# Causal and plain attention with an iterated coupled feed-forward, sixteen sequences

A Trainium2 kernel in raw Bass, and a series of changes to it. Each change is traced through the code, then its result is given.

The kernel keeps all sixteen sequences in SBUF as `X` and writes every engine's instruction stream by hand, with semaphores as the only order between engines inside a block. In `attention`, Vector takes the layer-norm moments and Pool applies them; PE turns the rows and makes queries, keys and values, and Activation and Vector split queries and keys into high and low parts. For each head PE computes the scores twice, once for Vector's row maxima and once, transposed and with the maximum folded in as an extra row, for Activation's exponentials. PE then multiplies by the values, Vector divides by the sums, and the projection is added back to `X`; these steps are pipelined over batches and four head groups, and the eight PSUM banks are shared out by use. `feed_forward` normalises chunks of 512 tokens, runs six coupling steps through a small network, and stores `X` when `out` is given.

## The inputs

The reference program's inputs, by name, type and shape:

~~~text
L0_attn_a_x: float32 [16, 256, 128]
L0_attn_a_w_qkv: float32 [384, 128]
L0_attn_a_w_out: float32 [128, 128]
L0_attn_b_ln_gamma: float32 [128]
L0_attn_b_ln_beta: float32 [128]
L0_attn_b_W_qkv: float32 [128, 384]
L0_attn_b_b_qkv: float32 [384]
L0_attn_b_W_proj: float32 [128, 128]
L0_attn_b_b_proj: float32 [128]
L0_ffn_cn_w1: float32 [128, 128]
L0_ffn_cn_b1: float32 [128]
L0_ffn_cn_w2: float32 [128, 64]
L0_ffn_cn_b2: float32 [64]
L0_ffn_cn_w3: float32 [64, 32]
L0_ffn_cn_b3: float32 [32]
L0_ffn_cn_w4: float32 [32, 1]
L0_ffn_cn_b4: float32 [1]
L0_ffn_gc_w1: float32 [128, 64]
L0_ffn_gc_b1: float32 [64]
L0_ffn_gc_w2: float32 [64, 32]
L0_ffn_gc_b2: float32 [32]
L0_ffn_gc_w3: float32 [32, 1]
L0_ffn_gc_b3: float32 [1]
L0_ffn_adaptive_range: float32 [1]
~~~

## The kernel

This version passes the check below. Parts that the changes do not touch are left out, as marked.

~~~python
from contextlib import ExitStack
import numpy as np
import concourse.bass as bass
from concourse import mybir
from concourse.alu_op_type import AluOpType as ALU
ACT = mybir.ActivationFunctionType
F32 = mybir.dt.float32
F32R = mybir.dt.float32r
BF16 = mybir.dt.bfloat16
AX = mybir.AxisListType.X
NB, T, D = 16, 256, 128
P = 128
NT = NB * T // P
H, DH = 16, 8
G, HG = 4, 4
GW = HG * DH
SL = 3 * GW
VB = 48
EPS = 1e-5
NEG = -1e30
CH = 512
NCH = NB * T // CH
CYCLES = 3
def wait(eng, sem, value):
    if isinstance(value, int) and value <= 0:
        return
    eng.wait_ge(sem, value)
# ... lines 28 to 35 left out
def build(nc, x, w_qkv, w_out, ln_gamma, ln_beta, W_qkv, b_qkv, W_proj, b_proj,
          cn_w1, cn_b1, cn_w2, cn_b2, cn_w3, cn_b3, cn_w4, cn_b4,
          gc_w1, gc_b1, gc_w2, gc_b2, gc_w3, gc_b3, adaptive_range, out):
    with ExitStack() as ctx:
        def sb(name, shape, dt=F32):
            return ctx.enter_context(nc.sbuf_tensor(name, shape, dt))
        S = {}
# ... lines 43 to 87 left out
def setup(nc, S, x, w_qkv, w_out, ln_gamma, ln_beta, W_qkv, b_qkv, W_proj, b_proj,
          cn_w1, cn_b1, cn_w2, cn_b2, cn_w3, cn_b3, cn_w4, cn_b4,
          gc_w1, gc_b1, gc_w2, gc_b2, gc_w3, gc_b3, adaptive_range):
    with ExitStack() as ctx:
        wa = ctx.enter_context(nc.sbuf_tensor("set_wa", [P, 3, D], F32))
        woa = ctx.enter_context(nc.sbuf_tensor("set_woa", [P, D], F32))
        woap = ctx.enter_context(nc.sbuf_tensor("woap", [P, D], F32))
        wb = ctx.enter_context(nc.sbuf_tensor("set_wb", [P, 3 * D], F32))
        band = ctx.enter_context(nc.sbuf_tensor("band", [P, HG, 4], F32))
        mask = ctx.enter_context(nc.sbuf_tensor("mask", [P, 2, P], F32))
        pickf = ctx.enter_context(nc.sbuf_tensor("pickf", [P, 4, P], F32))
        blocks = ctx.enter_context(nc.sbuf_tensor("blocks", [P, 4, GW], F32))
        ps = ctx.enter_context(nc.psum_tensor("ps_setup", [P, 2, 512], F32))
        def sem(name):
            return ctx.enter_context(nc.semaphore("set_" + name))
# ... lines 103 to 107 left out
        X = S["X"]
# ... lines 109 to 134 left out
        NLOAD = len(loads) + len(after_zero)
        @block.sync
        def _(sp):
            for n in range(4):
                sp.dma_start(X[:, 8 * n:8 * n + 8, :], tiles[:, 8 * n:8 * n + 8, :]).then_inc(x_in, 16)
            for dst, src in loads[::2]:
                sp.dma_start(dst, src).then_inc(w_in, 16)
            sp.wait_ge(zeroed, 1)
            for dst, src in after_zero:
                sp.dma_start(dst, src).then_inc(w_in, 16)
            sp.wait_ge(x_in, 64)
        @block.scalar
        def _(act):
            for dst, src in loads[1::2]:
                act.dma_start(dst, src).then_inc(w_in, 16)
        @block.gpsimd
        def _(pool):
            g = nc.gpsimd
            g.memset(S["w3"][:], 0.0).then_inc(zeroed, 1)
            g.memset(S["ident"][:], 0.0)
            g.memset(mask[:], 0.0)
            g.memset(band[:], 1.0)
            g.memset(S["max_row"][:], 0.0)
            g.memset(pickf[:], 0.0)
            g.memset(blocks[:], 1.0)
            g.memset(S["minus_half"][:], -0.5)
            g.memset(S["twist"][:], 0.0).then_inc(zeroed, 1)
            pool.wait_ge(zeroed, 2)
            g.affine_select(out=S["ident"][:], in_=S["ident"][:], compare_op=ALU.not_equal, fill=1.0,
                            base=0, pattern=[[-1, P]], channel_multiplier=1)
            g.affine_select(out=mask[:, 0, :], in_=mask[:, 0, :], compare_op=ALU.is_ge, fill=NEG,
                            base=0, pattern=[[-1, P]], channel_multiplier=1)
            g.affine_select(out=mask[:, 1, :], in_=mask[:, 1, :], compare_op=ALU.is_ge, fill=NEG,
                            base=0, pattern=[[1, P]], channel_multiplier=-1)
            g.affine_select(out=S["max_row"][:], in_=S["max_row"][:], compare_op=ALU.not_equal, fill=1.0,
                            base=-SL, pattern=[[-DH, HG]], channel_multiplier=1)
            g.affine_select(out=pickf[:], in_=pickf[:], compare_op=ALU.not_equal, fill=1.0,
                            base=0, pattern=[[-32, 4], [0, P]], channel_multiplier=1)
            for c0, shift, sign in ((0, 64, 1.0), (32, 64, -1.0), (64, -64, -1.0), (96, -64, 1.0)):
                g.affine_select(out=S["twist"][:, c0:c0 + 32], in_=S["twist"][:, c0:c0 + 32],
                                compare_op=ALU.not_equal, fill=sign, base=-(c0 + shift),
                                pattern=[[-1, 32]], channel_multiplier=1)
            g.affine_select(out=band[:], in_=band[:], compare_op=ALU.is_ge, fill=0.0,
                            base=0, pattern=[[-DH, HG], [-GW, 4]], channel_multiplier=1)
            g.affine_select(out=blocks[:], in_=blocks[:], compare_op=ALU.is_ge, fill=0.0,
                            base=0, pattern=[[-GW, 4], [0, GW]], channel_multiplier=1).then_inc(shaped, 1)
            pool.wait_ge(shaped, 1)
            g.affine_select(out=band[:], in_=band[:], compare_op=ALU.is_ge, fill=0.0,
                            base=DH - 1, pattern=[[DH, HG], [GW, 4]], channel_multiplier=-1)
            g.affine_select(out=blocks[:], in_=blocks[:], compare_op=ALU.is_ge, fill=0.0,
                            base=GW - 1, pattern=[[GW, 4], [0, GW]], channel_multiplier=-1).then_inc(shaped, 1)
        def slots(v):
            return v.rearrange("p (g r) -> p g r", r=GW).unsqueeze(2).broadcast_to([v.shape[0], G, 3, GW])
        @block.vector
        def _(dve):
            v = nc.vector
            dve.wait_ge(w_in, 16 * NLOAD)
            dve.wait_ge(shaped, 2)
            for n in range(2):
                last = v.tensor_copy(woap[:, 64 * n:64 * n + 64].rearrange("p (i w d) -> p i w d", i=HG, w=2),
                                     woa[:, 64 * n:64 * n + 64].rearrange("p (w i d) -> p i w d", w=2, i=HG))
            last.then_inc(permuted, 1)
            v.tensor_reduce(S["head_rows"][:], band[:], AX, ALU.add)
            v.tensor_copy(S["ident_h"][:], S["ident"][:])
            v.tensor_copy(S["causal_qk"][:], mask[:, 0, :].unsqueeze(1).broadcast_to([P, 2, P]))
            v.tensor_copy(S["causal_kq"][:], mask[:, 1, :].unsqueeze(1).broadcast_to([P, 2, P]))
            v.tensor_copy(S["pick"][:], pickf[:])
            v.tensor_scalar(S["w4"][:], blocks[:].rearrange("p j c -> p (j c)"), S["w4c"][:], None, ALU.mult)
            v.tensor_copy(S["g3"][:], S["g3c"][:].broadcast_to([D // 4, P]))
            v.tensor_scalar(S["ar3"][:], S["ar"][:], 0.3, None, ALU.mult)
            v.tensor_scalar(S["ar7"][:], S["ar"][:], 0.7, None, ALU.mult)
            v.tensor_scalar(S["cb4"][:], S["cb4"][:], 0.5, None, ALU.mult)
            v.tensor_scalar(S["gb3"][:], S["gb3"][:], 0.5, None, ALU.mult)
            for n in range(2):
                v.tensor_copy(S["wqkb"][:, n, :, :].rearrange("p g (s r) -> p g s r", s=3), slots(wb[:, n * D:(n + 1) * D]))
            v.tensor_copy(S["wvb"][:].rearrange("p (w n r) -> p w n r", w=2, n=2),
                          wb[:, 2 * D:3 * D].rearrange("p (n w r) -> p w n r", n=2, w=2))
            dve.wait_ge(turned, 1)
            for n in range(2):
                v.tensor_copy(S["wqka"][:, n, :, :].rearrange("p g (s r) -> p g s r", s=3), slots(ps[:, 0, n * D:(n + 1) * D]))
            v.tensor_copy(S["wva"][:].rearrange("p (w n r) -> p w n r", w=2, n=2),
                          ps[:, 0, 2 * D:3 * D].rearrange("p (n w r) -> p w n r", n=2, w=2))
            v.tensor_copy(S["woa"][:], ps[:, 1, 0:D]).then_inc(made, 1)
            dve.wait_ge(made, 1)
        @block.tensor
        def _(pe):
            pe.wait_ge(w_in, 16 * NLOAD)
            pe.wait_ge(shaped, 2)
            for n in range(3):
                nc.tensor.transpose(ps[:, 0, n * D:(n + 1) * D], wa[:, n, :], S["ident"][:])
            pe.wait_ge(permuted, 1)
            nc.tensor.transpose(ps[:, 1, 0:D], woap[:], S["ident"][:]).then_inc(turned, 1)
def attention(nc, S, ph):
    causal = ph == "a"
    scale = float(np.float32(1) / np.sqrt(DH).astype(np.float32)) if causal else float(DH ** -0.5)
    PW = 384 if causal else 512
    X, ident = S["X"], S["ident"]
    wqk, wv, wo = S["wqk" + ph], S["wv" + ph], S["wo" + ph]
    with ExitStack() as ctx:
        def sb(name, shape, dt=F32):
            return ctx.enter_context(nc.sbuf_tensor(name + "_" + ph, shape, dt))
        def sem(name):
            return ctx.enter_context(nc.semaphore(name + "_" + ph))
# ... lines 238 to 246 left out
        km = sb("km", [P, G, HG, T], F32R)
        vx = sb("vx", [P, 2, 2, 2 * HG * VB])
        rmax = sb("rmax", [P, 2, HG, 3])
        mw = sb("mw", [P, 2, 2, P])
        probs = sb("probs", [P, 2, HG, 512])
        os_ = sb("os", [P, 2 * T])
        rec = sb("rec", [P, 4 * 2 * HG])
        y = sb("y", [P, 2, D])
        yT = sb("yT", [P, T])
        ps = ctx.enter_context(nc.psum_tensor("ps_" + ph, [P, 8, 512], F32))
        ST = [ps[:, n, :] for n in range(2)]
        MX = [ps[:, 2 + n, :] for n in range(2)]
        O, GEN, TR, TAIL = (ps[:, n, :] for n in range(4, 8))
        xt, vg, gen, mt, mx, st, pv, ot, yt, pj = (sem(n) for n in (
            "xt_b", "vg_b", "gen_u", "mt_u", "mx_h", "st_h", "pv_u", "ot_b", "yt_b", "pj_b"))
        mrow, hi, kmr2, ex, osb, xnt, ytc = (sem(n) for n in ("mrow_u", "hi_u", "km2_u", "ex_h", "osb_b", "xnt_b", "ytc_b"))
        lo, red, mr, yn, res, vxr, lnr = (sem(n) for n in (
            "lo_u", "red_h", "mr_u", "yn_b", "res_b", "vx_b", "ln_b"))
        ln_step, max_step, rec_step = sem("ln_step"), sem("max_step"), sem("rec_step")
        vepsr, xn0r = sem("veps_n"), sem("xn0_b")
        filled, rsq, kmr = sem("filled"), sem("rsqrt_n"), sem("km_u")
        NORMS = 1 if causal else 2
        REC_STEPS = 1 if causal else 2
        block = ctx.enter_context(nc.Block())
        @block.gpsimd
        def _(pool):
            nc.gpsimd.memset(mw[:], 0.0)
            nc.gpsimd.memset(vx[:], 0.0).then_inc(filled, 1)
            pool.wait_ge(filled, 1)
            for w in range(2):
                ones = vx[:].rearrange("p a t (n e) -> p (a t n) e", e=VB)[:, :, 32 * w + DH:32 * w + DH + 1]
                last = nc.gpsimd.memset(ones, 1.0)
            last.then_inc(filled, 1)
            def norm(b, k):
                n, final = NORMS * b + k, k == NORMS - 1
                pool.wait_ge(vepsr, n + 1)
                nc.gpsimd.tensor_tensor(rstd[:], veps[:], S["minus_half"][:, 0:2], ALU.pow)
                src = xn0[:] if k else X[:, bass.ds(2 * b, 2), :]
                mean = mv[:, :, 0].unsqueeze(2).broadcast_to([P, 2, D])
                nc.gpsimd.tensor_tensor(centred[:], src, mean, ALU.subtract).then_inc(rsq, 1)
                pool.wait_ge(rsq, n + 1)
                if final:
                    wait(pool, xt, b)
                nc.gpsimd.tensor_tensor((xn if final else xn0)[:], centred[:], rstd[:].unsqueeze(2).broadcast_to([P, 2, D]),
                                        ALU.mult).then_inc(lnr if final else xn0r, 1)
            def mask_k(b, g):
                pool.wait_ge(lo, 4 * b + g + 1)
                nc.gpsimd.tensor_tensor(km[0:SL, g, 0:2, :], qk[0:SL, g, 1, :].bitcast(F32).unsqueeze(1).broadcast_to([SL, 2, T]),
                                        S["head_rows"][0:SL, 0:2].unsqueeze(2).broadcast_to([SL, 2, T]),
                                        ALU.mult).then_inc(kmr, 1)
            def add_bias(b):
                pool.wait_ge(res, b + 1)
                t = X[:, bass.ds(2 * b, 2), :]
                nc.gpsimd.tensor_tensor(t, t, S["bproj"][:].unsqueeze(1).broadcast_to([P, 2, D]), ALU.add)
            def batch(b, par, behind, ahead):
                for g in range(G):
                    b3, g3 = b + (g + 3) // G, (g + 3) % G
                    if ahead or g < 1:
                        mask_k(b3, g3)
                    if ahead == 2 and g >= G - 1 - NORMS and g < G - 1:
                        norm(b + 2, g - (G - 1 - NORMS))
                    if behind == 2 and g == 0 and not causal:
                        add_bias(b - 2)
            for k in range(NORMS):
                norm(0, k)
            for g in range(3):
                mask_k(0, g)
            for k in range(NORMS):
                norm(1, k)
            over_batches(pool, batch)
            if not causal:
                add_bias(NB - 2)
                add_bias(NB - 1)
        @block.tensor
        def _(pe):
            t_ = nc.tensor
            def diagonal(bank):
                return bank.rearrange("p (n a k) -> p n a k", n=2, a=2)[:, :, 0, :]
            def turn_x(b):
                wait(pe, lnr, b + 1)
                wait(pe, res, b - 2)
                wait(pe, vxr, b)
                for t in range(2):
                    last = t_.transpose(TAIL[:, t * P:(t + 1) * P], xn[:, t, :], ident[:])
                last.then_inc(xt, 1)
            def make_v(b, par):
                wait(pe, xnt, b + 1)
                wait(pe, ytc, b - 1)
                for t in range(2):
                    last = t_.matmul(TAIL[:, t * P:(t + 1) * P], xnT[:, par, t * P:(t + 1) * P], wv[:], start=True, stop=True)
                last.then_inc(vg, 1)
            def make_qk(b, par, g):
                u = 4 * b + g
                if g == 0:
                    wait(pe, xnt, b + 1)
                wait(pe, lo, u)
                for n in range(2):
                    last = t_.matmul(GEN[0:SL, n * T:(n + 1) * T], wqk[:, n, g, :], xnT[:, par, :], start=True, stop=True)
                last.then_inc(gen, 1)
            def scores_for_max(b, g, heads):
                u = 4 * b + g
                for i in heads:
                    h = 4 * u + i
                    if i == 0:
                        wait(pe, kmr, u + 1)
                    if i == 2:
                        wait(pe, kmr2, u + 1)
                    wait(pe, red, h - 1)
                    m, kh = MX[i % 2], km[0:SL, g, i, :]
                    if causal:
                        t_.matmul(m[:, 0:P], qk[0:SL, g, 0, 0:P], kh[:, 0:P], start=True, stop=True)
                        t_.matmul(m[:, P:3 * P], qk[0:SL, g, 0, P:T], kh, start=False, stop=True, skip_group_check=True)
                        last = t_.matmul(diagonal(m), S["ident_h"][:], S["causal_qk"][:], start=False, stop=True,
                                         skip_group_check=True)
                    else:
                        for t in range(2):
                            last = t_.matmul(m[:, t * T:(t + 1) * T], qk[0:SL, g, 0, t * P:(t + 1) * P], kh,
                                             start=True, stop=True)
                    last.then_inc(mx, 1)
            def turn_max(b, g):
                u = 4 * b + g
                wait(pe, mr, u + 1)
                wait(pe, mrow, u)
                for t in range(2):
                    last = t_.transpose(TR[:, t * P:(t + 1) * P], mw[:, g % 2, t, :], ident[:])
                last.then_inc(mt, 1)
            def scores(b, g, i):
                h = 16 * b + 4 * g + i
                if i == 0:
                    wait(pe, mrow, 4 * b + g + 1)
                wait(pe, ex, h - 1)
                s, q = ST[i % 2], qk[:, g, 0, :]
                if causal:
                    t_.matmul(s[:, T:3 * P], km[:, g, i, P:T], q[:, P:T], start=True, stop=True)
                    t_.matmul(s[:, 0:T], km[:, g, i, 0:P], q, start=False, stop=True, skip_group_check=True)
                    last = t_.matmul(diagonal(s), S["ident_h"][:], S["causal_kq"][:], start=False, stop=True,
                                     skip_group_check=True)
                else:
                    for c in range(2):
                        last = t_.matmul(s[:, c * T:(c + 1) * T], km[:, g, i, c * P:(c + 1) * P], q, start=True, stop=True)
                last.then_inc(st, 1)
            def times_v(b, par, g):
                if g == 0:
                    wait(pe, osb, b)
                    wait(pe, vxr, b + 1)
                wait(pe, ex, 16 * b + 4 * g + 4)
                w, n = g % 2, g // 2
                for c in range(2):
                    for i in range(HG):
                        skip = P if causal and c else 0
                        col = (n * HG + i) * VB + 16 * w
                        last = t_.matmul(O[32 * i:32 * i + 32, n * T + skip:(n + 1) * T], vx[:, par, c, col:col + 32],
                                         probs[:, g % 2, i, c * T:(c + 1) * T - skip], start=(g == 0 and c == 0),
                                         stop=(g == G - 1 and c == 1), skip_group_check=True)
                last.then_inc(pv, 1)
            def turn_o(b, has_x):
                wait(pe, osb, b + 1)
                wait(pe, res, b)
                if has_x:
                    pe.wait_ge(xnt, b + 3)
                for t in range(2):
                    for n in range(2):
                        last = t_.transpose(TAIL[:, (2 * t + n) * P:(2 * t + n + 1) * P],
                                            os_[:, n * T + t * P:n * T + (t + 1) * P], ident[:])
                last.then_inc(ot, 1)
            def turn_y(b):
                wait(pe, yn, b + 1)
                for t in range(2):
                    last = t_.transpose(TAIL[:, t * P:(t + 1) * P], y[:, t, :], ident[:])
                last.then_inc(yt, 1)
            def project(b, has_v):
                wait(pe, ytc, b + 1)
                if has_v:
                    pe.wait_ge(vxr, b + 3)
                for t in range(2):
                    last = t_.matmul(TAIL[:, t * P:(t + 1) * P], yT[:, t * P:(t + 1) * P], wo[:], start=True, stop=True)
                last.then_inc(pj, 1)
            def batch(b, par, behind, ahead):
                more = ahead > 0
                for g in range(G):
                    (b1, g1), (b2, g2), (b3, g3) = ((b + (g + n) // G, (g + n) % G) for n in (1, 2, 3))
                    if more or g < 1:
                        make_qk(b3, (par + (g + 3) // G) % 2, g3)
                    scores(b, g, 0)
                    scores(b, g, 1)
                    if more and g == 0:
                        turn_x(b + 1)
                    if more or g < 2:
# ... lines 435 to 441 left out
                    if behind and g == 1:
                        turn_o(b - 1, more)
                    if behind and g == 2:
                        turn_y(b - 1)
                    if more or g < 2:
                        scores_for_max(b2, g2, (2,))
                    scores(b, g, 2)
                    if more or g < 2:
                        scores_for_max(b2, g2, (3,))
                    scores(b, g, 3)
                    if more and g == 2:
                        make_v(b + 1, 1 - par)
                    if behind and g == 3:
                        project(b - 1, more)
            pe.wait_ge(filled, 2)
            turn_x(0)
            make_v(0, 0)
            make_qk(0, 0, 0)
            make_qk(0, 0, 1)
            scores_for_max(0, 0, range(HG))
            turn_max(0, 0)
            make_qk(0, 0, 2)
            scores_for_max(0, 1, range(HG))
            over_batches(pe, batch)
            times_v(NB - 1, 1, G - 1)
            turn_o(NB - 1, False)
            turn_y(NB - 1)
            project(NB - 1, False)
        @block.scalar
        def _(act):
            a = nc.scalar
            def copy_xT(b, par):
                act.wait_ge(xt, b + 1)
                if causal:
                    a.activation(xnT[:, par, :], TAIL[:, 0:T], ACT.Identity).then_inc(xnt, 1)
                else:
                    a.activation(xnT[:, par, :], TAIL[:, 0:T], ACT.Identity, bias=S["beta"][:],
                                 scale=S["gamma"][:]).then_inc(xnt, 1)
            def high_parts(b, g):
                act.wait_ge(gen, 4 * b + g + 1)
                if causal:
                    a.activation(qk[0:SL, g, :, :].rearrange("p n t -> p (n t)"), GEN[0:SL, :], ACT.Identity).then_inc(hi, 1)
                else:
                    for n in range(2):
                        last = a.activation(qk[0:SL, g, n, :], GEN[0:SL, n * T:(n + 1) * T], ACT.Identity,
                                            bias=S["bqk"][0:SL, n, g:g + 1])
                    last.then_inc(hi, 1)
            def mask_k(b, g):
                act.wait_ge(lo, 4 * b + g + 1)
                for i in (2, 3):
                    last = a.activation(km[0:SL, g, i, :], qk[0:SL, g, 1, :].bitcast(F32), ACT.Copy,
                                        scale=S["head_rows"][0:SL, i:i + 1])
                last.then_inc(kmr2, 1)
            def max_row(b, g):
                act.wait_ge(mt, 4 * b + g + 1)
                a.activation(qk[SL:P, g, 0, :], TR[SL:P, 0:T], ACT.Identity).then_inc(mrow, 1)
            def exponentials(b, g, i):
                act.wait_ge(st, 16 * b + 4 * g + i + 1)
                a.activation(probs[:, g % 2, i, 0:PW], ST[i % 2][:, 0:PW], ACT.Exp, scale=scale).then_inc(ex, 1)
            def copy_o(b):
                act.wait_ge(pv, 4 * b + 4)
                wait(act, ot, b)
                a.activation(os_[:], O, ACT.Identity).then_inc(osb, 1)
            def copy_yT(b):
                act.wait_ge(yt, b + 1)
                wait(act, pj, b)
                a.activation(yT[:], TAIL[:, 0:T], ACT.Identity).then_inc(ytc, 1)
            def batch(b, par, behind, ahead):
                more = ahead > 0
                for g in range(G):
                    (b1, g1), (b3, g3) = ((b + (g + n) // G, (g + n) % G) for n in (1, 3))
                    if more or g < 1:
                        high_parts(b3, g3)
                    exponentials(b, g, 0)
                    exponentials(b, g, 1)
                    if more and g == 0:
                        copy_xT(b + 1, 1 - par)
                    if behind and g == 0:
                        copy_o(b - 1)
                    if more or g < 3:
                        max_row(b1, g1)
                    if behind and g == 2:
                        copy_yT(b - 1)
                    exponentials(b, g, 2)
                    exponentials(b, g, 3)
                    if more or g < 1:
                        mask_k(b3, g3)
            copy_xT(0, 0)
            high_parts(0, 0)
            mask_k(0, 0)
            high_parts(0, 1)
            mask_k(0, 1)
            max_row(0, 0)
            high_parts(0, 2)
            mask_k(0, 2)
            over_batches(act, batch)
            copy_o(NB - 1)
            copy_yT(NB - 1)
        @block.vector
        def _(dve):
            v = nc.vector
            def source(b, k, t):
                return xn0[:, t, :] if k else X[:, bass.ds(2 * b + t, 1), :].rearrange("p a d -> p (a d)")
            def norm_sums(b, k):
                if k:
                    dve.wait_ge(xn0r, b + 1)
                else:
                    wait(dve, lnr, b)
                for t in range(2):
                    last = v.bn_stats(stats[:, t, :], source(b, k, t))
                last.then_inc(ln_step, 1)
            def norm_moments(b, k):
                for t in range(2):
                    last = v.bn_aggr(mv[:, t, :], stats[:, t, :])
                last.then_inc(ln_step, 1)
                dve.wait_ge(ln_step, 2 * (NORMS * b + k) + 2)
                v.tensor_scalar(veps[:], mv[:, :, 1], EPS, None, ALU.add).then_inc(vepsr, 1)
            def layernorm(b):
                for k in range(NORMS):
                    norm_sums(b, k)
                    dve.wait_ge(ln_step, 2 * (NORMS * b + k) + 1)
                    norm_moments(b, k)
            def copy_v(b, par):
                dve.wait_ge(vg, b + 1)
                for w in range(2):
                    o = vx[:, par, :, :].rearrange("p t (n e) -> p t n e", e=VB)[:, :, :, 32 * w:32 * w + DH]
                    i = TAIL[:, 0:T].rearrange("p (t w n d) -> p t w n d", t=2, w=2, d=DH)[:, :, w]
                    if causal:
                        last = v.tensor_copy(o, i)
                    else:
                        bv = S["bv"][:, 64 * w:64 * w + 64].rearrange("p (n d) -> p n d", d=DH)
                        last = v.tensor_tensor(o, i, bv.unsqueeze(1).broadcast_to([P, 2, 2 * HG, DH]), ALU.add)
                last.then_inc(vxr, 1)
            def low_parts(b, g):
                u = 4 * b + g
                dve.wait_ge(hi, u + 1)
                for n, r in ((0, 2 * GW), (1, GW)):
                    part, full = qk[r:r + GW, g, n, :], GEN[r:r + GW, n * T:(n + 1) * T]
                    if causal:
                        last = v.tensor_tensor(part, full, part.bitcast(F32), ALU.subtract)
                    else:
                        last = v.scalar_tensor_tensor(part, full, S["bqk"][r:r + GW, n, g:g + 1], part.bitcast(F32),
                                                      ALU.add, ALU.subtract)
                last.then_inc(lo, 1)
            def maxima(b, g, heads):
                for i in heads:
                    h = 16 * b + 4 * g + i
                    dve.wait_ge(mx, h + 1)
                    if causal:
                        v.reduce_max(rmax[:, g % 2, i, 0:3], MX[i % 2][:, 0:3 * P].rearrange("p (n k) -> p n k", k=P), AX).then_inc(red, 1)
                    else:
                        v.reduce_max(rmax[:, g % 2, i, 0:2], MX[i % 2].rearrange("p (n k) -> p n k", k=T), AX).then_inc(red, 1)
            def spread_maxima(b, g):
                u, r = 4 * b + g, rmax[:, g % 2]
                dve.wait_ge(red, 4 * u + 4)
                wait(dve, mt, u - 1)
                if causal:
                    v.tensor_tensor(r[:, :, 1], r[:, :, 1], r[:, :, 2], ALU.max).then_inc(max_step, 1)
                    dve.wait_ge(max_step, u + 1)
                o = mw[:, g % 2, :, SL:P].rearrange("p t (i e) -> p t i e", e=DH)[:, :, :, 0]
                v.tensor_scalar(o, r[:, :, 0:2].rearrange("p i t -> p t i"), -1.0, None, ALU.mult).then_inc(mr, 1)
            def normalise(b):
                dve.wait_ge(ot, b + 1)
                n = REC_STEPS * b
                o = TAIL.rearrange("p (n e) -> p n e", e=2 * DH)
                if causal:
                    v.reciprocal(rec[:], o[:, :, DH]).then_inc(rec_step, 1)
                    dve.wait_ge(rec_step, n + 1)
                else:
                    v.tensor_scalar(rec[:], o[:, :, DH], 1e-12, None, ALU.max).then_inc(rec_step, 1)
                    dve.wait_ge(rec_step, n + 1)
                    v.reciprocal(rec[:], rec[:]).then_inc(rec_step, 1)
                    dve.wait_ge(rec_step, n + 2)
                wait(dve, yt, b)
                v.tensor_tensor(y[:].rearrange("p t (n d) -> p (t n) d", d=DH), o[:, :, 0:DH],
                                rec[:].unsqueeze(2).broadcast_to([P, 4 * 2 * HG, DH]), ALU.mult).then_inc(yn, 1)
            def add_residual(b):
                dve.wait_ge(pj, b + 1)
                t = X[:, bass.ds(2 * b, 2), :]
                v.tensor_tensor(t, TAIL[:, 0:T].rearrange("p (t d) -> p t d", t=2), t, ALU.add).then_inc(res, 1)
            def batch(b, par, behind, ahead):
                more = ahead > 0
                for g in range(G):
                    (b2, g2), (b3, g3) = ((b + (g + n) // G, (g + n) % G) for n in (2, 3))
                    if behind == 2 and g == 0:
                        add_residual(b - 2)
                    if more or g < 2:
                        maxima(b2, g2, (0, 1))
                    if more or g < 1:
                        low_parts(b3, g3)
                    if behind and g == 1:
                        normalise(b - 1)
                    if more and g == 3:
                        copy_v(b + 1, 1 - par)
                    norm = {3 - NORMS: 0, 2: NORMS - 1}.get(g) if ahead == 2 else None
                    if norm is not None:
                        norm_sums(b + 2, norm)
                        dve.wait_ge(ln_step, 2 * (NORMS * (b + 2) + norm) + 1)
                    if more or g < 2:
                        maxima(b2, g2, (2, 3))
                    if norm is not None:
# ... lines 643 to 662 left out
def feed_forward(nc, S, ph, out):
    X, ident = S["X"], S["ident"]
    TT = CH // P
    HB = NCH // 2
    STEPS = 2 * CYCLES
    with ExitStack() as ctx:
        def sb(name, shape, dt=F32):
            return ctx.enter_context(nc.sbuf_tensor(name + "_" + ph, shape, dt))
        def sem(name):
            return ctx.enter_context(nc.semaphore(name + "_" + ph))
# ... lines 673 to 694 left out
        ps = ctx.enter_context(nc.psum_tensor("ps_" + ph, [P, 8, CH], F32))
# ... lines 696 to 706 left out
        def over_chunks(eng, body):
            for i in range(2):
                body(i, i % 2)
            with eng.Fori(1, NCH // 2) as it:
                body(2 * it, 0)
                body(2 * it + 1, 1)
        @block.tensor
        def _(pe):
            m_ = nc.tensor
            def turn(i, par):
                wait(pe, lnr, i + 1)
                wait(pe, ocp, i - 1)
                for n in range(TT):
                    last = m_.transpose(H1[par][:, n * P:(n + 1) * P], xn[:, par, n, :], ident[:])
                last.then_inc(xt, 1)
                wait(pe, ocp, i + 1)
                wait(pe, tcp, i - 1)
                m_.matmul(H2[par], S["twist"][:], o[:, bass.ds(i, 1), :].rearrange("p a n -> p (a n)"),
                          start=True, stop=True).then_inc(tw, 1)
            over_chunks(pe, turn)
            m_.matmul(H3[0:D // 2, 0:NB], S["g1"][:], sums[:], start=True, stop=True).then_inc(gmm, 1)
            pe.wait_ge(gact, 1)
            m_.matmul(H3[0:D // 4, 0:NB], S["g2"][:], gh1[:], start=True, stop=True).then_inc(gmm, 1)
            pe.wait_ge(gact, 2)
            m_.matmul(H3[:, 0:NB], S["g3"][:], gh2[:], start=True, stop=True).then_inc(gmm, 1)
            pe.wait_ge(gact, 3)
            pe.wait_ge(tcp, NCH)
            def layer1(k, j):
                n = HB * k + j
                wait(pe, odone, HB * (k - 2) + j + 1 if k >= 2 else 0)
                wait(pe, g1a, n - 1)
                m_.matmul(H1[j % 2], S["w1"][:], o[:, HB * (k % 2) + j, :], start=True, stop=True).then_inc(h1m, 1)
            def layer2(k, j):
                n = HB * k + j
# ... lines 741 to 743 left out
                r = 64 * (j % 2)
                m_.matmul(H2[j // 2][r:r + 64, :], S["w2"][:], h1[:, j % 2, :], start=True, stop=True).then_inc(h2m, 1)
            def layer3(k, n):
                pe.wait_ge(g2a, 2 * k + n + 1)
                wait(pe, g3a, k)
                m_.matmul(H3[64 * n:64 * n + 64, :], S["w3"][:], h2[:, n, :], start=True, stop=True).then_inc(h3m, 1)
            def layer4(k):
                pe.wait_ge(g3a, k + 1)
                wait(pe, tha, k)
                m_.matmul(H4, S["w4"][:], h3[:], start=True, stop=True).then_inc(h4m, 1)
            def spread(k, j):
                n = HB * k + j
# ... lines 756 to 758 left out
                m_.matmul(BC[j % 2], S["pick"][:, j, :], chigh[:], start=True, stop=False)
                m_.matmul(BC[j % 2], S["pick"][:, j, :], clow[:], start=False, stop=True).then_inc(bcm, 1)
            for k in range(STEPS):
                layer1(k, 0)
# ... lines 763 to 798 left out
        def _(act):
            a = nc.scalar
            def copies(i, par):
                act.wait_ge(xt, i + 1)
                for n in range(2):
                    last = a.activation(o[:, bass.ds(i, 1), n * T:(n + 1) * T].rearrange("p a n -> p (a n)"),
                                        H1[par][:, n * T:(n + 1) * T], ACT.Identity,
                                        accum_out=sums[:, bass.ds(2 * i + n, 1)])
                last.then_inc(ocp, 1)
                act.wait_ge(tw, i + 1)
                a.activation(t[:, bass.ds(i, 1), :].rearrange("p a n -> p (a n)"), H2[par], ACT.Identity).then_inc(tcp, 1)
            over_chunks(act, copies)
            act.wait_ge(gmm, 1)
            a.activation(gh1[:], H3[0:D // 2, 0:NB], ACT.Gelu, bias=S["gb1"][:], scale=1.0 / T).then_inc(gact, 1)
            act.wait_ge(gmm, 2)
            a.activation(gh2[:], H3[0:D // 4, 0:NB], ACT.Gelu, bias=S["gb2"][:]).then_inc(gact, 1)
            act.wait_ge(gmm, 3)
            a.activation(gate[:], H3[:, 0:NB], ACT.Tanh, bias=S["gb3"][:], scale=0.5).then_inc(gact, 1)
            def gelu1(k, j):
                n = HB * k + j
                act.wait_ge(h1m, n + 1)
                wait(act, h2m, n - 1)
                a.activation(h1[:, j % 2, :], H1[j % 2], ACT.Gelu, bias=S["cb1"][:]).then_inc(g1a, 1)
            def gelu2(k, n):
                act.wait_ge(h2m, HB * k + 2 * n + 2)
                wait(act, h3m, 2 * k + n - 1)
                a.activation(h2[:, n, :], H2[n], ACT.Gelu, bias=S["cb2"][:]).then_inc(g2a, 1)
            def gelu3(k):
                act.wait_ge(h3m, 2 * k + 2)
                wait(act, h4m, k)
                a.activation(h3[:], H3, ACT.Gelu, bias=S["cb3"][:]).then_inc(g3a, 1)
            def tanh(k):
                act.wait_ge(h4m, k + 1)
                wait(act, cr, k)
                a.activation(th[:], H4, ACT.Tanh, bias=S["cb4"][:], scale=0.5).then_inc(tha, 1)
            for k in range(STEPS):
                gelu1(k, 0)
                if k:
                    gelu2(k - 1, 1)
                    gelu3(k - 1)
                gelu1(k, 1)
                if k:
                    tanh(k - 1)
                gelu1(k, 2)
                gelu1(k, 3)
                gelu2(k, 0)
            k = STEPS - 1
            gelu2(k, 1)
            gelu3(k)
            tanh(k)
        @block.vector
        def _(dve):
            v = nc.vector
            def source(i, n):
                return X[:, bass.ds(TT * i + n, 1), :].rearrange("p a d -> p (a d)")
            def norm_sums(i):
                for n in range(TT):
                    last = v.bn_stats(stats[:, n, :], source(i, n))
                last.then_inc(ln_step, 1)
            def norm_moments(i, par):
                for n in range(TT):
                    last = v.bn_aggr(mv[:, par, n, :], stats[:, n, :])
                last.then_inc(ln_step, 1)
                dve.wait_ge(ln_step, 2 * i + 2)
                v.tensor_scalar(veps[:, par, :], mv[:, par, :, 1], EPS, None, ALU.add).then_inc(vepsr, 1)
            def norm_apply(i, par):
                dve.wait_ge(rsq, i + 1)
                wait(dve, xt, i - 1)
                for n in range(TT):
                    last = v.tensor_scalar(xn[:, par, n, :], source(i, n), mv[:, par, n, 0:1], rstd[:, par, n:n + 1],
                                           ALU.subtract, ALU.mult)
                last.then_inc(lnr, 1)
            def norm(i, par):
                norm_sums(i)
# ... lines 873 to 878 left out
            dve.wait_ge(gact, 3)
            v.tensor_scalar(offs[:], gate[:], S["ar7"][:], 0.1, ALU.mult, ALU.add).then_inc(off_step, 1)
            dve.wait_ge(off_step, 1)
            for j in range(HB):
# ... lines 883 to 886 left out
            def coupling(k):
# ... lines 888 to 895 left out
                dve.wait_ge(c_step, 2 * k + 2)
                v.tensor_tensor(clow[:], c[:], chigh[:].bitcast(F32), ALU.subtract).then_inc(cr, 1)
            def update(k, j):
                n, q = HB * k + j, HB * (k % 2) + j
                again = k < STEPS - 2
                dve.wait_ge(bcm, n + 1)
                wait(dve, tdone, HB * (k - 2) + j + 1 if k >= 2 else 0)
                z = v.tensor_tensor(z_t[:, j % 2, :], BC[j % 2], t[:, q, :], ALU.mult)
                if again:
# ... lines 905 to 907 left out
                dve.wait_ge(zr, n + 1)
                v.tensor_tensor(o[:, q, :], o[:, q, :], z_t[:, j % 2, :], ALU.add).then_inc(odone, 1)
            dve.wait_ge(tcp, NCH)
            for k in range(1, STEPS):
                coupling(k - 1)
                for j in range(HB):
                    update(k - 1, j)
            def add(n):
                dve.wait_ge(fin, n + 1)
                x = X[:, TT * n:TT * (n + 1), :].rearrange("p a d -> p (a d)")
                v.tensor_tensor(x, H1[n % 2], x, ALU.add).then_inc(xdone, 1)
            k = STEPS - 1
            coupling(k)
# ... lines 921 to 926 left out
        def _(pool):
            def inverse_root(i, par):
                pool.wait_ge(vepsr, i + 1)
                nc.gpsimd.tensor_tensor(rstd[:, par, :], veps[:, par, :], S["minus_half"][:, 0:TT], ALU.pow).then_inc(rsq, 1)
            over_chunks(pool, inverse_root)
            for k in range(STEPS - 2):
                for j in range(HB):
                    q = HB * (k % 2) + j
                    pool.wait_ge(zr, HB * k + j + 1)
                    nc.gpsimd.tensor_tensor(t[:, q, :], t[:, q, :], z_o[:, j % 2, :], ALU.subtract).then_inc(tdone, 1)
        if out is not None:
            tiles = out.rearrange("b (t p) d -> p (b t) d", p=P)
            @block.sync
            def _(sp):
                for n in range(NCH):
                    sp.wait_ge(xdone, n + 1)
                    sp.dma_start(tiles[:, TT * n:TT * (n + 1), :], X[:, TT * n:TT * (n + 1), :]).then_inc(stored, 16)
                sp.wait_ge(stored, 16 * NCH)
INPUTS = ["L0_attn_a_x", "L0_attn_a_w_qkv", "L0_attn_a_w_out", "L0_attn_b_ln_gamma", "L0_attn_b_ln_beta",
# ... lines 946 to 949 left out
def kernel(**inputs):
# ... lines 951 to 956 left out
    for name in INPUTS:
        a = _np.ascontiguousarray(inputs[name])
        arrays["in_" + name] = a
        args.append(nc.dram_tensor("in_" + name, a.shape, _mybir.dt.from_np(a.dtype), kind="ExternalInput").ap())
    out = nc.dram_tensor("out_x", (NB, T, D), _mybir.dt.float32, kind="ExternalOutput").ap()
# ... lines 962 to 965 left out
~~~

## The check

Each version is built for the chip and then run in the instruction-level simulator with its race detector on. The run must end, and the outputs must be finite and agree with the reference within bounds. A version can fail by a data race (a PSUM bank conflict among them), a semaphore race, a deadlock, NaN or inf, wrong values, a read of memory that it has not written, or a refusal by the build. The simulator fills memory that was never written with NaN and refuses most reads of bytes that still belong to an earlier tile.

## Change 1, to the kernel above

~~~diff
--- before.py
+++ after.py
@@ -556,21 +556,32 @@
                 last.then_inc(ln_step, 1)
                 dve.wait_ge(ln_step, 2 * (NORMS * b + k) + 2)
                 v.tensor_scalar(veps[:], mv[:, :, 1], EPS, None, ALU.add).then_inc(vepsr, 1)
+            def norm_apply(b, k):
+                final = k == NORMS - 1
+                dve.wait_ge(rsq, NORMS * b + k + 1)
+                if final:
+                    wait(dve, xt, b)
+                for t in range(2):
+                    last = v.tensor_scalar((xn if final else xn0)[:, t, :], source(b, k, t), mv[:, t, 0:1],
+                                           rstd[:, t:t + 1], ALU.subtract, ALU.mult)
+                last.then_inc(lnr if final else xn0r, 1)
             def layernorm(b):
                 for k in range(NORMS):
                     norm_sums(b, k)
                     dve.wait_ge(ln_step, 2 * (NORMS * b + k) + 1)
                     norm_moments(b, k)
+                    norm_apply(b, k)
             def copy_v(b, par):
                 dve.wait_ge(vg, b + 1)
-                for w in range(2):
-                    o = vx[:, par, :, :].rearrange("p t (n e) -> p t n e", e=VB)[:, :, :, 32 * w:32 * w + DH]
-                    i = TAIL[:, 0:T].rearrange("p (t w n d) -> p t w n d", t=2, w=2, d=DH)[:, :, w]
-                    if causal:
-                        last = v.tensor_copy(o, i)
-                    else:
-                        bv = S["bv"][:, 64 * w:64 * w + 64].rearrange("p (n d) -> p n d", d=DH)
-                        last = v.tensor_tensor(o, i, bv.unsqueeze(1).broadcast_to([P, 2, 2 * HG, DH]), ALU.add)
+                for t in range(2):
+                    for w in range(2):
+                        o = vx[:, par, t, :].rearrange("p (n e) -> p n e", e=VB)[:, :, 32 * w:32 * w + DH]
+                        c = t * P + 64 * w
+                        i = TAIL[:, c:c + 64].rearrange("p (n d) -> p n d", d=DH)
+                        if causal:
+                            last = v.tensor_copy(o, i)
+                        else:
+                            last = v.tensor_tensor(o, i, S["bv"][:, 64 * w:64 * w + 64].rearrange("p (n d) -> p n d", d=DH), ALU.add)
                 last.then_inc(vxr, 1)
             def low_parts(b, g):
                 u = 4 * b + g
@@ -583,6 +594,11 @@
                         last = v.scalar_tensor_tensor(part, full, S["bqk"][r:r + GW, n, g:g + 1], part.bitcast(F32),
                                                       ALU.add, ALU.subtract)
                 last.then_inc(lo, 1)
+                dve.wait_ge(lo, u + 1)
+                for i in (0, 1):
+                    last = v.tensor_scalar(km[0:SL, g, i, :], qk[0:SL, g, 1, :].bitcast(F32), S["head_rows"][0:SL, i:i + 1],
+                                           None, ALU.mult)
+                last.then_inc(kmr, 1)
             def maxima(b, g, heads):
                 for i in heads:
                     h = 16 * b + 4 * g + i
~~~

The change adds `norm_apply` to the Vector engine's `layernorm`, splits `copy_v` by `t`, and makes `low_parts` write heads 0 and 1 of `km` and increment `kmr`. Two things are to be checked: whether `kmr` reaches `u + 1` only once `km` for that unit is complete and has one ordered writer, and whether `lnr` and `xn0r` count each finished `xn` and `xn0` exactly once.

For each unit Pool's `mask_k` writes `km[0:SL, g, 0:2, :]` behind `pool.wait_ge(lo, 4 * b + g + 1)` and adds 1 to `kmr`. `low_parts` now writes the same two heads behind `dve.wait_ge(lo, u + 1)` and adds 1 as well. One `lo` count releases both and neither awaits the other, so `km` has two unordered writers, and `kmr` gains 2 per unit and reaches `u + 1` while one of them may still be writing.

`xn` breaks before that, because `low_parts(0, 0)` needs `hi`, hence `gen`, `xnt`, `xt` and `lnr`. In phase a `NORMS` is 1, so `k = 0` is final. For batch 0 `norm_moments` raises `vepsr` to 1, and Pool's subtract then raises `rsq` to 1.

That single count releases Pool's multiply into `xn` and also `norm_apply`, whose `v.tensor_scalar` calls write `xn[:, t, :]`. The `xt` waits have value 0 and return at once. No line orders the two writes of `xn`: a data race. `lnr` also counts batch 0 twice.

Verdict: it fails with a data race.

Result: the version failed with a data race.

~~~text
RaceCondition: Single-core race (core 0)
WRITE(xn_a) without proper synchronization with prior op WRITE(xn_a) which is DVE instruction #30, but this WRITE is only synchronized with DVE instructions through #29.
Prior Instruction I-2432 : DVE TensorScalarPtr wait:S[rsqrt_n_a]>=1 out=[dt.float32@xn_a_set:[[256, 128], [1, 128]]] in=[dt.float32@X_set:[[4096, 128], [1, 128]], dt.float32@mv_a_set:[[4, 128], [1, 1]], dt.float32@rstd_a_set:[[2, 128], [1, 1]]] op0=AluOpType.subtract reverse0=False op1=AluOpType.mult reverse1=False apply_transpose=False is_tensor_scalar_addr=False is_scalar_tensor_tensor=False is_tensor_tensor_scan=False negate_second_output=False 
[cut]
~~~

## Change 2, to the kernel above

~~~diff
--- before.py
+++ after.py
@@ -354,8 +354,8 @@
                     wait(pe, red, h - 1)
                     m, kh = MX[i % 2], km[0:SL, g, i, :]
                     if causal:
-                        t_.matmul(m[:, 0:P], qk[0:SL, g, 0, 0:P], kh[:, 0:P], start=True, stop=True)
-                        t_.matmul(m[:, P:3 * P], qk[0:SL, g, 0, P:T], kh, start=False, stop=True, skip_group_check=True)
+                        t_.matmul(m[:, 0:T], qk[0:SL, g, 0, 0:P], kh, start=True, stop=True)
+                        t_.matmul(m[:, P:3 * P], qk[0:SL, g, 0, P:T], kh, start=True, stop=True, skip_group_check=True)
                         last = t_.matmul(diagonal(m), S["ident_h"][:], S["causal_qk"][:], start=False, stop=True,
                                          skip_group_check=True)
                     else:
~~~

In the causal branch of `scores_for_max`, the first matmul now writes `m[:, 0:T]` from all of `kh`, and the second carries `start=True`. Two things are to be checked: whether columns `P:2P` of `m` end with the second matmul's product alone, and whether what columns `0:P` hold after the `causal_qk` matmul gives a maximum under which `probs` stays finite with nonzero sums.

`m` is one 512-column bank, and the first matmul writes columns 0:256. The second carries `start=True`. The Trainium skill's page "PSUM — Partial Sum Buffer" states that such a matmul clears written bits, not data, over the whole bank on the 32-partition quadrants it writes, here all four, and overwrites its own columns, here 128:384. PE matmuls complete in program order, so `P:2P` hold queries `P:T` against keys `0:P` alone, and columns 0:128 keep data with clear bits.

The `causal_qk` matmul has `start=False` and addresses 0:128 and 256:384. It adds on 256:384. On 0:128 it overwrites, leaving 0 up to the diagonal and `NEG` beyond, so the maximum for queries `0:P` is 0 and `exponentials` sees their scores unshifted.

`normalise` divides by the sum of the same exponentials, so the shift cancels; each row keeps its own key, so the sum is positive. With `scale` 0.354, leaving fp32's range takes a product near 246: from unit-variance rows of `xn`, fully aligned 8-entry heads of RMS 5.5. Inside that range `probs` is finite.

Verdict: it passes the check.

Result: the version passed the check.

## Change 3, on top of change 2

~~~diff
--- before.py
+++ after.py
@@ -377,8 +377,8 @@
                 wait(pe, ex, h - 1)
                 s, q = ST[i % 2], qk[:, g, 0, :]
                 if causal:
-                    t_.matmul(s[:, T:3 * P], km[:, g, i, P:T], q[:, P:T], start=True, stop=True)
-                    t_.matmul(s[:, 0:T], km[:, g, i, 0:P], q, start=False, stop=True, skip_group_check=True)
+                    t_.matmul(s[:, P:3 * P], km[:, g, i, P:T], q, start=True, stop=True)
+                    t_.matmul(s[:, 0:T], km[:, g, i, 0:P], q, start=True, stop=True, skip_group_check=True)
                     last = t_.matmul(diagonal(s), S["ident_h"][:], S["causal_kq"][:], start=False, stop=True,
                                      skip_group_check=True)
                 else:
~~~

In the causal branch of `scores`, the first matmul now writes `s[:, P:3 * P]` from all of `q`, and the second carries `start=True`. Two things are to be checked: whether columns `P:2P` of `s` end with the product of `km[:, g, i, 0:P]` alone, and whether columns `2P:3P` hold scores plus `causal_kq` when `exponentials` reads them.

The first matmul puts `km[:, g, i, P:T]` against all of `q` into columns 128:384 of `s`, a 512-column bank. The second writes columns 0:256 with `start=True`. PE matmuls finish in program order and a starting matmul overwrites the columns it addresses, so `P:2P` end with `km[:, g, i, 0:P]` against queries `P:T` alone. This place holds.

A starting matmul also clears the written bits of the whole 2 KiB bank on the 32-partition quadrants it writes, here all four. After the second matmul the bits are set on 0:256 and clear on 256:384, where the scores of the first are still stored. The `causal_kq` matmul, `start=False`, addresses 0:128 and 256:384 through `diagonal(s)`. On 0:128 it adds. On 256:384 it meets clear bits and overwrites, leaving 0 or `NEG` with no score.

`exponentials` turns each such 0 into exp(0) = 1, whatever the key's score and the query's maximum. `times_v` then weighs these keys alike for queries `P:T` of every sequence, so the causal attention output has wrong values.

Verdict: it gives wrong values.

Result: the version gave wrong values.

~~~text
output 0 (16, 256, 128): relative error 1.209e-01 (under 2e-2 is asked for); farthest at (0, 243, 60): -1.9297771453857422 for 4.454791069030762
~~~
